# A change to a kernel

A Trainium2 kernel in Tile. Each change is traced through the code before it is run; then its result is given, and at the end why.

## The inputs

From the reference program:

~~~python
kernel_name = 'mk_decoder_postln_d1_seqx_r4_22a964'
~~~

The reference program's inputs, by name, type and shape:

~~~text
x: float32 [32, 256, 256]
ctx_1024: float32 [32, 120, 256]
L0_attn_latent_w: float32 [256, 72]
L0_attn_latent_b: float32 [72]
L0_attn_Wd_w: float32 [16, 256, 72]
L0_attn_Wd_b: float32 [16, 72]
L0_attn_out_w: float32 [1152, 256]
L0_attn_out_b: float32 [256]
L0_xattn_Wq: float32 [256, 16, 64]
L0_xattn_Wk: float32 [256, 16, 64]
L0_xattn_Wv: float32 [256, 16, 64]
L0_xattn_Wo: float32 [16, 64, 256]
L0_ffn_gate_w: float32 [16, 256]
L0_ffn_Wg: float32 [16, 512, 256]
L0_ffn_Wu: float32 [16, 512, 256]
L0_ffn_Wd: float32 [16, 256, 512]
L0_ffn_Ws_g: float32 [512, 256]
L0_ffn_Ws_u: float32 [512, 256]
L0_ffn_Ws_d: float32 [256, 512]
~~~

## The kernel

This version passes the check below. Parts that the changes do not touch are left out, as marked.

~~~python
from contextlib import ExitStack
import concourse.bass as bass
import concourse.tile as tile
from concourse import mybir
from concourse._compat import with_exitstack
from concourse.masks import make_identity
F32 = mybir.dt.float32
AF = mybir.ActivationFunctionType
ALU = mybir.AluOpType
AX = mybir.AxisListType
PSUM = bass.MemoryType.PSUM
P = 128
NEG = -1.0e30
EPS = 1e-5
@with_exitstack
def decoder_kernel(
    ctx: ExitStack,
    tc: tile.TileContext,
    x: bass.AP,
    ctxT: bass.AP,
    latent_w: bass.AP,
    latent_b: bass.AP,
# ... lines 23 to 38 left out
):
    nc = tc.nc
    B, T, C = x.shape
    S2 = ctxT.shape[2]
    L = latent_w.shape[1]
    H = wd_w.shape[1] // L
    DH = wq.shape[1] // H
    E, _, F = wg.shape
    CAP = int(T * 2.0 / E)
    TC = T // P
    DC = C // P
    FC = F // P
    HG = 4
    NG = H // HG
    ZC = H * L // P
    QC = H * DH // P
    HB = min(16, B)
    BG = P // E
    BQ = P // CAP
    NBK = HB // BQ
    SBK = BG // BQ
    XW = C + E
    LM = 64
    LR = L - LM
    KB = 32
    RB = P // KB
    QW = P // BQ
    QSCALE = 1.0 / float(C // H) ** 0.5
    XSCALE = float(DH) ** -0.5
    assert TC == 2 and DC == 2 and B % HB == 0 and HB % BG == 0
    assert LR * NG == 32 and HG == 4 and DH == 64 and ZC == H * LM // P + 1 and QC == 2 * HG
    assert CAP == 32 and BG * E == P and BG % BQ == 0 and HB * CAP <= 512 and NBK == 4
    const = ctx.enter_context(tc.tile_pool(name="const", bufs=1))
    dram = ctx.enter_context(tc.tile_pool(name="dram", bufs=1, space=bass.MemoryType.DRAM))
    keep = ctx.enter_context(tc.tile_pool(name="keep", bufs=1))
    ps = ctx.enter_context(tc.tile_pool(name="ps", bufs=2, space=PSUM))
    ident = const.tile([P, P], F32, name="ident")
    make_identity(nc, ident)
    mask = const.tile([P, 3 * P], F32, name="mask")
# ... lines 78 to 87 left out
    for r in range(RB):
        rows = slice(r * KB, (r + 1) * KB)
        own = mask[rows, 2 * P :]
        if r:
            nc.gpsimd.memset(own[:, 0 : r * KB], NEG)
        nc.gpsimd.tensor_copy(own[:, rows], mask[rows, rows])
    rows_i = const.tile([P, 1], mybir.dt.int32, name="rows_i")
    nc.gpsimd.iota(rows_i, pattern=[[0, 1]], base=0, channel_multiplier=1)
# ... lines 96 to 98 left out
    row0 = const.tile([P, 1], F32, name="row0")
    nc.vector.tensor_copy(row0, rows_i)
    nc.vector.tensor_scalar(row0, row0, float(T), None, ALU.mult)
    mhalf = const.tile([P, TC], F32, name="mhalf")
    nc.gpsimd.memset(mhalf, -0.5)
    warm = const.tile([P, 1], F32, name="warm")
    cold = ps.tile([P, 512], F32, tag="l", bufs=2, name="cold")
    def warm_up(n):
        for _ in range(n):
            nc.tensor.matmul(cold[:, 0:P], ident, ident, start=True, stop=True)
    BUFS = {"l": 2, "r": 6}
    def bank(tag, shape, name):
        n = 1
        for s in shape[1:]:
            n *= s
        t = ps.tile([P, 512], F32, tag=tag, bufs=BUFS[tag], name=name)[: shape[0], :n]
        if len(shape) == 3:
            t = t.rearrange("p (a b) -> p a b", a=shape[1])
        return t
    def urgent():
        return tc.high_priority(offset=600)
    def moments(pool, r, name):
        n = r.shape[1]
        mv = pool.tile([P, n, 2], F32, tag="mv", bufs=2, name=f"mv_{name}")
        rstd = pool.tile([P, n], F32, tag="rstd", bufs=2, name=f"rstd_{name}")
        with urgent():
            st = pool.tile([P, n, 6], F32, tag="st", bufs=2, name=f"st_{name}")
# ... lines 126 to 132 left out
    def normalised(dst, r, mv, rstd):
        with urgent():
            for t in range(r.shape[1]):
                nc.vector.tensor_scalar(
                    dst[:, t, :],
                    r[:, t, :],
                    mv[:, t, 0:1],
                    rstd[:, t : t + 1],
                    ALU.subtract,
                    ALU.mult,
                )
    def layernorm(pool, dst, r, name):
        normalised(dst, r, *moments(pool, r, name))
    def transposed(dst, src, name):
        turned = bank("r", [P, DC, T], name)
        for d in range(DC):
            for t in range(TC):
                nc.tensor.transpose(
                    turned[:, d, t * P : (t + 1) * P], src[t][:, d * P : (d + 1) * P], ident
                )
        with urgent():
            nc.vector.tensor_copy(dst, turned)
    def project(acc, pairs):
        n = len(pairs)
        for i, (lhsT, rhs) in enumerate(pairs):
            nc.tensor.matmul(acc, lhsT, rhs, start=(i == 0), stop=(i == n - 1))
    scs = [keep.tile([P, TC, BG, E], F32, name=f"sc_{g}") for g in range(B // BG)]
    offs = [keep.tile([P, SBK, E], mybir.dt.int32, name=f"offs_{g}") for g in range(B // BG)]
    xrows = [dram.tile([BQ * T, XW], F32, tag=f"rows{k}", name=f"rows_{k}") for k in range(B // BQ)]
    acc = [dram.tile([BQ * T, C], F32, tag=f"acc{k}", name=f"acc_{k}") for k in range(B // BQ)]
    x2ts = [dram.tile([P, DC, 2, T], F32, tag=f"x2t{k}", name=f"x2t_{k}") for k in range(B // 2)]
    def block_rows(s):
        return slice((s % BQ) * T, (s % BQ + 1) * T)
    cross_pools = ExitStack()
    cw = cross_pools.enter_context(tc.tile_pool(name="cw", bufs=1))
    ap = cross_pools.enter_context(tc.tile_pool(name="ca", bufs=2))
    score_pools = ExitStack()
    kp = score_pools.enter_context(tc.tile_pool(name="kw", bufs=1, side="right"))
    self_pools = ExitStack()
    wp = self_pools.enter_context(tc.tile_pool(name="sw", bufs=1))
    sp = self_pools.enter_context(tc.tile_pool(name="sa", bufs=2))
    LW = LM + HG * LR
    lat_sb = kp.tile([P, DC, LW], F32, name="lat_sb")
    latb = wp.tile([LW, 1], F32, name="latb")
    outb = wp.tile([P, C], F32, name="outb")
    wd_sb = kp.tile([P, DC, H * L], F32, name="wd_sb")
    wdb_sb = wp.tile([L, H], F32, name="wdb_sb")
    wdbs = wp.tile([P, ZC], F32, name="wdbs")
    ow_sb = wp.tile([P, ZC, C], F32, name="ow_sb")
    wq_sb = cw.tile([P, DC, H * DH], F32, name="wq_sb")
    wk_sb = kp.tile([P, DC, H * DH], F32, name="wk_sb")
    wv_sb = kp.tile([P, DC, H * DH], F32, name="wv_sb")
    wo_sb = cw.tile([P, QC, C], F32, name="wo_sb")
    gw_sb = cw.tile([P, DC, QW], F32, name="gw_sb")
    kr = kp.tile([P, NG, T], F32, name="kr")
    nc.gpsimd.memset(kr, 0.0)
    nc.gpsimd.memset(gw_sb, 0.0)
    xsms = [[cw.tile([P, HG, P], F32, name=f"xsm_{o}_{k}") for k in range(2)] for o in range(2)]
# ... lines 191 to 195 left out
    def first_weights():
# ... lines 197 to 199 left out
        by_part = wd_w.rearrange("(c p) n -> p c n", p=P)
        for part in (slice(0, HG * L), slice(HG * L, H * L)):
            nc.sync.dma_start(out=raw[:, :, part], in_=by_part[:, :, part])
        nc.scalar.dma_start(out=latb[0:L], in_=latent_b.unsqueeze(1))
        for j in range(1, HG):
            nc.scalar.dma_start(
                out=latb[LM + j * LR : LM + (j + 1) * LR], in_=latent_b[LM:].unsqueeze(1)
            )
        nc.scalar.dma_start(out=wdb_sb, in_=wd_b)
        nc.scalar.activation(warm, mhalf[:, 0:1], AF.Exp)
        by_column = wd_b[LM:, :].rearrange("l (g j o) -> j (l g) o", j=HG, o=1)
        for j in range(HG):
            nc.sync.dma_start(
                out=wdbs[j * 32 : (j + 1) * 32, ZC - 1 : ZC], in_=by_column[j]
            )
        nc.vector.tensor_copy(
            lat_sb[:, :, L:].rearrange("p c (j l) -> p c j l", l=LR),
            lat_sb[:, :, LM:L].unsqueeze(2).to_broadcast([P, DC, HG - 1, LR]),
        )
        load(1)
        nc.sync.dma_start(out=outb, in_=out_b.partition_broadcast(P))
    def pack(copy, g):
        at = slice(2 * g * P, 2 * (g + 1) * P)
        copy(
            wd_sb[:, :, at].rearrange("p c (h l) -> p c h l", l=LM),
            by_head[:, :, g * HG : (g + 1) * HG, 0:LM],
        )
    def order_first():
        for odd in range(2):
            nc.vector.tensor_scalar(
                wdbs[odd * LM : (odd + 1) * LM, 0 : H // 2],
                wdb_sb[0:LM, :].rearrange("l (c two) -> l c two", two=2)[:, :, odd],
                QSCALE,
                None,
                ALU.mult,
            )
        pack(nc.vector.tensor_copy, 0)
    def order_others():
        nc.vector.tensor_scalar(
            wdbs[:, ZC - 1 : ZC], wdbs[:, ZC - 1 : ZC], QSCALE, None, ALU.mult
        )
        for d in range(DC):
            nc.vector.tensor_copy(
                wd_sb[:, d, H * LM :].rearrange("p (j l g) -> p j l g", j=HG, l=LR),
                by_head[:, d, :, LM:].rearrange("p (g j) l -> p j l g", j=HG),
            )
        for g in range(1, NG):
            pack(nc.gpsimd.tensor_copy, g)
    def load_weights(pairs):
        for t, w in pairs:
            nc.sync.dma_start(out=t, in_=w.rearrange("(c p) n -> p c n", p=P))
    def out_weights(part):
        by_pair = out_w.rearrange("(c two l) d -> two l c d", two=2, l=L)
        nc.sync.dma_start(
            out=ow_sb[part * LM : (part + 1) * LM, 0 : ZC - 1, :], in_=by_pair[part, 0:LM]
        )
        for h in range(part * H // 2, (part + 1) * H // 2):
            lo = h * LR
            nc.sync.dma_start(
                out=ow_sb[lo : lo + LR, ZC - 1, :], in_=out_w[h * L + LM : (h + 1) * L, :]
            )
    states = [{} for _ in range(B)]
    pairs = [{} for _ in range(B // 2)]
    def load(s):
        st = states[s]
        st["nm"] = f"{s}"
        st["x"] = sp.tile([P, TC, C], F32, tag="x", bufs=3, name=f"x_{s}")
        nc.sync.dma_start(out=st["x"], in_=x[s].rearrange("(t p) d -> p t d", p=P))
        st["xb"] = sp.tile([P, C], F32, tag="xb", bufs=1, name=f"xb_{s}")
        for r in range(RB):
            t0 = T - (r + 1) * KB
            nc.sync.dma_start(out=st["xb"][r * KB : (r + 1) * KB, :], in_=x[s, t0 : t0 + KB, :])
    def load_context(m):
        pairs[m] = {"c": ap.tile([P, DC, 2, S2], F32, tag="c", bufs=2, name=f"c_{m}")}
        both_rows = ctxT[2 * m : 2 * m + 2].rearrange("s (c p) k -> p c s k", p=P)
        for c in range(DC):
            nc.sync.dma_start(out=pairs[m]["c"][:, c], in_=both_rows[:, c])
    def turn_x(s):
        st = states[s]
        st["xT"] = sp.tile([P, DC, T], F32, tag="xT", name=f"xT_{st['nm']}")
        transposed(st["xT"], (st["x"][:, 0, :], st["xb"]), f"pxT_{st['nm']}")
    def add_bias(s):
        st = states[s]
        for t in range(TC):
            nc.gpsimd.tensor_tensor(st["x"][:, t, :], st["x"][:, t, :], outb, ALU.add)
    def keys(s):
        st = states[s]
        pk = bank("r", [LW, T], f"pk_{st['nm']}")
        project(pk, [(lat_sb[:, c, :], st["xT"][:, c, :]) for c in range(DC)])
        st["kT"] = sp.tile([LW, T], F32, tag="kT", name=f"kT_{st['nm']}")
        st["kD"] = sp.tile([P, T], F32, tag="kD", name=f"kD_{st['nm']}")
        with urgent():
            nc.scalar.activation(st["kT"], pk, AF.Identity, bias=latb)
            nc.vector.tensor_scalar(st["kD"][LM:], pk[0:LM], latb[0:LM], None, ALU.add)
    def place_keys(s):
        for g in range(NG):
            nc.sync.dma_start(out=kr[g::NG, g, :], in_=states[s]["kT"][LM:, :])
    def values(s):
        st = states[s]
        pv = bank("r", [P, TC, L], f"pv_{st['nm']}")
        for t in range(TC):
            nc.tensor.transpose(
                pv[:, t, :], st["kT"][0:L, t * P : (t + 1) * P], ident[:L, :L]
            )
        v = sp.tile([P, TC, L], F32, tag="v", bufs=1, name=f"v_{st['nm']}")
        with urgent():
            nc.vector.tensor_copy(v, pv)
        st["v"] = dram.tile([P, TC, L], F32, tag="vd", bufs=2, name=f"vd_{st['nm']}")
        nc.sync.dma_start(out=st["v"], in_=v)
    def place_values(s):
        vals = states[s]["vals"] = sp.tile([P, RB, TC, L], F32, tag="vals", name=f"vals_{s}")
        by_block = states[s]["v"].rearrange("(b i) t l -> i b (t l)", i=KB)
        for r in range(RB):
            nc.sync.dma_start(
                out=vals[r * KB : (r + 1) * KB].rearrange("i b t l -> i b (t l)"),
                in_=by_block,
            )
    def query_rest(s):
        st = states[s]
        pq = bank("r", [P, T], f"pq8_{st['nm']}")
        w0 = (ZC - 1) * P
        project(pq, [(wd_sb[:, d, w0 : w0 + P], st["xT"][:, d, :]) for d in range(DC)])
        st["q8"] = sp.tile([P, T], F32, tag="q8", name=f"q8_{st['nm']}")
        with urgent():
            nc.scalar.activation(
                st["q8"], pq, AF.Identity, bias=wdbs[:, ZC - 1 : ZC], scale=QSCALE
            )
    def queries(s, g):
        st = states[s]
        q = sp.tile([P, 2, T], F32, tag="qT", bufs=2, name=f"qT_{st['nm']}_{g}")
        st["qT", g] = q
        c0 = 2 * g
        pq = bank("r", [P, 2, T], f"pq_{st['nm']}_{g}")
        for a in range(2):
            w0 = (c0 + a) * P
            project(
                pq[:, a, :],
                [(wd_sb[:, d, w0 : w0 + P], st["xT"][:, d, :]) for d in range(DC)],
            )
        with urgent():
            for a in range(2):
                nc.scalar.activation(
                    q[:, a, :],
                    pq[:, a, :],
                    AF.Identity,
                    bias=wdbs[:, c0 + a : c0 + a + 1],
                    scale=QSCALE,
                )
    SEG = (slice(0, P), slice(P, 3 * P))
    def scores(s, g):
        st = states[s]
        nm = f"{st['nm']}_{g}"
        pS = [bank("r", [P, 3 * P], f"pS_{nm}_{j}") for j in range(HG)]
        wide = range(TC - 1, -1, -1)
        for t in wide:
            for j in range(HG):
                rows = slice(j * 32, (j + 1) * 32)
                nc.tensor.matmul(
                    pS[j][:, SEG[t]],
                    st["q8"][rows, t * P : (t + 1) * P],
                    kr[rows, g, 0 : (t + 1) * P],
                    start=(t == TC - 1),
                    stop=False,
                )
        for a in range(2):
            for t in wide:
                for odd in range(2):
                    rows = slice(odd * LM, (odd + 1) * LM)
                    k = st["kD"] if odd else st["kT"]
                    nc.tensor.matmul(
                        pS[2 * a + odd][:, SEG[t]],
                        st["qT", g][rows, a, t * P : (t + 1) * P],
                        k[rows, 0 : (t + 1) * P],
                        start=False,
                        stop=(t == 0),
                    )
        sm = sp.tile([P, HG, 3 * P], F32, tag="sm", bufs=2, name=f"sm_{nm}")
        for j in range(HG):
            nc.vector.tensor_tensor(sm[:, j, :], pS[j], mask, ALU.add)
        st["sm", g] = sm
    def peaks(src, n, nm):
        nmax = ap.tile([P, n], F32, tag="nmax", bufs=8, name=f"nmax_{nm}")
        nc.vector.tensor_reduce(nmax, src, AX.X, ALU.max, negate=True)
        return nmax
    def exponentials(dst, src, nmax, nm):
        n = src.shape[1]
        rs = ap.tile([P, n, 1], F32, tag="rs", bufs=8, name=f"rs_{nm}")
        for a in range(n):
            nc.scalar.activation(
                dst[:, a, :],
                src[:, a, :],
                AF.Exp,
                bias=nmax[:, a : a + 1],
                accum_out=rs[:, a, :],
            )
        return rs
    def divide(dst, rs):
        nc.vector.reciprocal(rs, rs)
        nc.gpsimd.tensor_tensor(dst, dst, rs.to_broadcast(list(dst.shape)), ALU.mult)
    def peak(s, g):
        st = states[s]
        for t in range(TC):
            st["max", g, t] = peaks(st["sm", g][:, :, SEG[t]], HG, f"{st['nm']}_{g}_{t}")
    def ex(s, g, t):
        st = states[s]
        block = st["sm", g][:, :, SEG[t]]
        st["rs", g, t] = exponentials(block, block, st["max", g, t], f"{st['nm']}_{g}_{t}")
    def over(s, g, t):
        st = states[s]
        divide(st["sm", g][:, :, SEG[t]], st["rs", g, t])
    def weights(s, g):
        peak(s, g)
        for t in range(TC):
            ex(s, g, t)
            over(s, g, t)
    HH = H // 2
    def turn(s, g, t):
        st = states[s]
        k = g % 2
        if k == 0:
            st["d", t] = sp.tile(
                [P, (t + 1) * RB, HH, KB], F32, tag=f"d{t}", bufs=1, name=f"d_{s}_{g}_{t}"
            )
        nc.vector.transpose(
            st["d", t][:, :, k * HG : (k + 1) * HG, :].rearrange("p b h i -> p h b i"),
            st["sm", g][:, :, SEG[t]].rearrange("p h (b i) -> p h b i", i=KB),
        )
    def turns(s, g):
        for t in range(TC):
            turn(s, g, t)
    def keys_of(r):
        first = [(0, b, (b, 0)) for b in range(r + 1)]
        second = [(1, b, (b, 0)) for b in range(RB)]
        return first + second + [(1, RB + b, (b, 1)) for b in range(r, RB)]
    def weigh(s, half):
        st = states[s]
        pzs = [bank("r", [L, TC, HH * KB], f"pz_{st['nm']}_{half}_{r}") for r in range(RB)]
        steps = [keys_of(r) for r in range(RB)]
        for i in range(len(steps[0])):
            for r in range(RB):
                t, b, at = steps[r][i]
                rows = slice(r * KB, (r + 1) * KB)
                nc.tensor.matmul(
                    pzs[r][:, t, :],
                    st["vals"][rows, at[0], at[1], :],
                    st["d", t][rows, b].rearrange("p h i -> p (h i)"),
                    start=(i == 0),
                    stop=(i == len(steps[0]) - 1),
                )
        z = sp.tile([L, HH, T], F32, tag="z", bufs=1, name=f"z_{st['nm']}_{half}")
        blocks_of = z.rearrange("p h (b i) -> p b h i", i=KB)
        for r in range(RB):
            dst = blocks_of[:, r : 2 * RB - r : 2 * RB - 1 - 2 * r, :, :]
            src = pzs[r].rearrange("p t (h i) -> p t h i", i=KB)
            with urgent():
                if r % 2:
                    nc.vector.tensor_copy(dst, src)
                else:
                    nc.scalar.copy(dst, src)
        if half == 0:
            st["zT"] = sp.tile([P, ZC, T], F32, tag="zT", bufs=1, name=f"zT_{st['nm']}")
        rest = dram.tile([HH, LR, T], F32, tag=f"rest{half}", bufs=2, name=f"rest_{s}_{half}")
        nc.sync.dma_start(out=rest.rearrange("h l q -> l h q"), in_=z[LM:, :, :])
        for odd in range(2):
            nc.sync.dma_start(
                out=st["zT"][odd * LM : (odd + 1) * LM, half * HG : (half + 1) * HG, :],
                in_=z[0:LM, odd::2, :],
            )
        nc.sync.dma_start(
            out=st["zT"][half * LM : (half + 1) * LM, ZC - 1, :],
            in_=rest.rearrange("h l q -> (h l) q"),
        )
    def latent_out(s):
        st = states[s]
        po = bank("r", [P, TC, C], f"po_{st['nm']}")
        for t in range(TC):
            project(
                po[:, t, :],
                [(st["zT"][:, c, t * P : (t + 1) * P], ow_sb[:, c, :]) for c in range(ZC)],
            )
        r1 = ap.tile([P, TC, C], F32, tag="r", bufs=1, name=f"r1_{st['nm']}")
        with urgent():
            nc.vector.tensor_tensor(r1, po, st["x"], ALU.add)
        st["r1"] = r1
    def moments_x1(s):
        st = states[s]
        st["m1"] = moments(ap, st["r1"], f"1_{st['nm']}")
    def norm_x1(s):
        st = states[s]
        st["x1"] = ap.tile([P, TC, C], F32, tag="x1", name=f"x1_{st['nm']}")
        normalised(st["x1"], st["r1"], *st["m1"])
    def turn_x1(s):
        st = states[s]
        st["x1T"] = ap.tile([P, DC, T], F32, tag="xnT", bufs=1, name=f"x1T_{st['nm']}")
        transposed(st["x1T"], [st["x1"][:, t, :] for t in range(TC)], f"px1T_{st['nm']}")
    def cross_keys(m, n, chunks=(0, 2)):
        pair = pairs[m]
        if 0 in chunks:
            pair["kxT", 4 * n] = ap.tile(
                [P, 4, 2, S2], F32, tag=f"kxT{n}", bufs=1, name=f"kxT_{m}_{n}"
            )
        kxT = pair["kxT", 4 * n]
        for c in chunks:
            pkx = bank("r", [P, 2, 2 * S2], f"pkx_{m}_{n}_{c}")
            for a in range(2):
                w0 = (4 * n + c + a) * P
                project(
                    pkx[:, a, :],
                    [
                        (
                            wk_sb[:, d, w0 : w0 + P],
                            pair["c"][:, d].rearrange("p s k -> p (s k)"),
                        )
                        for d in range(DC)
                    ],
                )
            with urgent():
                nc.scalar.copy(kxT[:, c : c + 2].rearrange("p a s k -> p a (s k)"), pkx)
    def cross_values(s, n):
        st = states[s]
        c = pairs[s // 2]["c"][:, :, s % 2, :]
        if n == 0:
            st["vx"] = ap.tile([S2, H, DH], F32, tag="vx", bufs=2, name=f"vx_{st['nm']}")
# ... lines 523 to 532 left out
    def cross_queries(s, c0, c):
        st = states[s]
        if c == 0:
            st["qxT", c0] = ap.tile([P, HG, T], F32, tag="qxT", name=f"qxT_{st['nm']}_{c0}")
        pqx = bank("r", [P, 2, T], f"pqx_{st['nm']}_{c0 + c}")
        for a in range(2):
            w0 = (c0 + c + a) * P
            project(
                pqx[:, a, :],
                [(wq_sb[:, d, w0 : w0 + P], st["x1T"][:, d, :]) for d in range(DC)],
            )
        with urgent():
            nc.scalar.mul(st["qxT", c0][:, c : c + 2, :], pqx, XSCALE)
    def cross_scores(s, c0, t):
        st = states[s]
        nm = f"{st['nm']}_{c0}_{t}"
        pLs = [bank("l", [P, HG, S2], f"pL_{nm}_{odd}") for odd in range(2)]
        for j in range(HG):
            for odd in range(2):
                rows = slice(odd * DH, (odd + 1) * DH)
                nc.tensor.matmul(
                    pLs[odd][:, j, :],
                    st["qxT", c0][rows, j, t * P : (t + 1) * P],
                    pairs[s // 2]["kxT", c0][rows, j, s % 2, :],
                    start=True,
                    stop=True,
                )
        st["pL", c0, t] = pLs
    def cross_peak(s, c0, t):
        st = states[s]
        for odd in range(2):
            st["xmax", odd] = peaks(
                st["pL", c0, t][odd], HG, f"x{st['nm']}_{c0}_{t}_{odd}"
            )
    def cross_ex(s, c0, t, odd):
        st = states[s]
        nm = f"x{st['nm']}_{c0}_{t}_{odd}"
        sm = xsms[odd][t]
        st["xrs", odd] = exponentials(sm[:, :, 0:S2], st["pL", c0, t][odd], st["xmax", odd], nm)
        st["xsm", c0, t, odd] = sm
    def cross_over(s, c0, t, odd):
        st = states[s]
        divide(st["xsm", c0, t, odd][:, :, 0:S2], st["xrs", odd])
    def cross_weights(s, c0, t):
        cross_peak(s, c0, t)
        for odd in range(2):
            cross_ex(s, c0, t, odd)
            cross_over(s, c0, t, odd)
    def by_keys(s, c0, t):
        st = states[s]
        if ("xpt", c0) not in st:
            st["xpt", c0] = ap.tile(
                [P, TC * RB, 2 * HG, KB], F32, tag="xpt", bufs=1, name=f"xpt_{st['nm']}_{c0}"
            )
        return st["xpt", c0][:, t * RB : (t + 1) * RB, :, :]
    def cross_turn(s, c0, t, odd):
        st = states[s]
# ... lines 590 to 592 left out
        for j in range(HG):
            nc.tensor.transpose(pT[:, j, :], st["xsm", c0, t, odd][:, j, 0:S2], ident)
        src = pT.rearrange("p h (r i) -> p r h i", i=KB)
        with urgent():
            if odd:
                nc.scalar.copy(dst, src)
            else:
                nc.vector.tensor_copy(dst, src)
    def cross_spread(s, c0, t, odd):
        st = states[s]
        nm = f"{st['nm']}_{c0}_{t}"
        if odd == 0:
            st["xb"] = ap.tile([P, RB, 2 * HG, KB], F32, tag="xblk", bufs=1, name=f"xb_{nm}")
# ... lines 606 to 612 left out
        blocks_of = dram.tile([P, RB * n], F32, tag="xblk", bufs=4, name=f"xd_{nm}")
# ... lines 614 to 618 left out
    def cross_weigh(s, c0):
        st = states[s]
        if c0 == 0:
            st["cxT"] = ap.tile([P, QC, T], F32, tag="cxT", bufs=1, name=f"cxT_{st['nm']}")
        for j0 in range(0, HG, 2):
            pc = bank("r", [P, 2, T], f"pc_{st['nm']}_{c0}_{j0}")
            for a in range(2):
                for odd in range(2):
                    nc.tensor.matmul(
                        pc[odd * DH : (odd + 1) * DH, a, :],
                        st["vx"][:, 2 * (c0 + j0 + a) + odd, :],
                        st["xpt", c0][0:S2, :, odd * HG + j0 + a, :],
                        start=True,
                        stop=True,
                    )
            dst = st["cxT"][:, c0 + j0 : c0 + j0 + 2, :]
            with urgent():
                if j0:
                    nc.scalar.copy(dst, pc)
                else:
                    nc.vector.tensor_copy(dst, pc)
    def cross_out(s):
        st = states[s]
        po2 = bank("r", [P, TC, C], f"po2_{st['nm']}")
        for t in range(TC):
            project(
                po2[:, t, :],
                [(st["cxT"][:, c, t * P : (t + 1) * P], wo_sb[:, c, :]) for c in range(QC)],
            )
        r2 = ap.tile([P, TC, C], F32, tag="r", bufs=1, name=f"r2_{st['nm']}")
        with urgent():
            nc.vector.tensor_tensor(r2, po2, st["x1"], ALU.add)
        st["r2"] = r2
    def moments_x2(s):
        st = states[s]
        st["m2"] = moments(ap, st["r2"], f"2_{st['nm']}")
    def norm_x2(s):
        st = states[s]
        st["x2"] = ap.tile([P, TC, C], F32, tag="x2", bufs=1, name=f"x2_{st['nm']}")
        normalised(st["x2"], st["r2"], *st["m2"])
    def store_x2(s):
        st = states[s]
        rows = xrows[s // BQ][block_rows(s), 0:C]
        nc.sync.dma_start(out=rows.rearrange("(t p) d -> p t d", p=P), in_=st["x2"])
        sums = acc[s // BQ][block_rows(s), :]
        nc.sync.dma_start(out=sums.rearrange("(t p) d -> p t d", p=P), in_=st["x2"])
    def turn_x2(s):
        st = states[s]
        b, i = divmod(s, BQ)
        if i == 0:
            blocks[b] = ap.tile([P, DC, BQ, T], F32, tag="x2T", bufs=1, name=f"x2T_{b}")
        x2T = blocks[b][:, :, i, :]
        transposed(x2T, [st["x2"][:, t, :] for t in range(TC)], f"px2T_{st['nm']}")
        nc.sync.dma_start(out=x2ts[s // 2][:, :, s % 2, :], in_=x2T)
        states[s] = {}
    def route(b):
        pg = bank("r", [P, T], f"pg_{b}")
        for d in range(DC):
            for i in range(BQ):
                nc.tensor.matmul(
                    pg[i * QW : (i + 1) * QW, :],
                    gw_sb[:, d, :],
# ... lines 681 to 684 left out
        gT = ap.tile([P, T], F32, tag="gT", bufs=1, name=f"gT_{b}")
# ... lines 686 to 688 left out
    def score(b):
        pg = bank("r", [P, TC * BQ, QW], f"pgT_{b}")
        gT = blocks.pop(b)
        for t in range(TC):
            nc.tensor.transpose(
                pg[:, t * BQ : (t + 1) * BQ, :].rearrange("p i e -> p (i e)"),
                gT[:, t * P : (t + 1) * P],
                ident,
            )
        n = TC * BQ
        logits = pg[:, :, 0:E]
        gmax = ap.tile([P, n], F32, tag="gmax", bufs=1, name=f"gmax_{b}")
        ge = ap.tile([P, n, E], F32, tag="gexp", bufs=1, name=f"gexp_{b}")
        gsum = ap.tile([P, n, 1], F32, tag="gsum", bufs=1, name=f"gsum_{b}")
        nc.vector.tensor_reduce(gmax, logits, AX.X, ALU.max, negate=True)
        nc.vector.tensor_tensor(
            ge, logits, gmax.unsqueeze(2).to_broadcast([P, n, E]), ALU.add
        )
        nc.scalar.activation(ge, ge, AF.Exp)
        nc.vector.tensor_reduce(gsum.rearrange("p n o -> p (n o)"), ge, AX.X, ALU.add)
        nc.vector.reciprocal(gsum, gsum)
        g, i0 = b // SBK, b % SBK * BQ
        for t in range(TC):
            sc = scs[g][:, t, i0 : i0 + BQ, :]
            half = slice(t * BQ, (t + 1) * BQ)
            nc.vector.tensor_tensor(
                sc, ge[:, half, :], gsum[:, half, :].to_broadcast([P, BQ, E]), ALU.mult
            )
            rows = xrows[b][:, C:].rearrange("(i t p) e -> t p i e", t=TC, p=P)
            nc.sync.dma_start(out=rows[t], in_=sc)
    def select(g):
        sc = scs[g]
        pst = bank("r", [P, T], f"pst_{g}")
        for t in range(TC):
            nc.tensor.transpose(
                pst[:, t * P : (t + 1) * P], sc[:, t].rearrange("p b e -> p (b e)"), ident
            )
        left = ap.tile([P, T], F32, tag="left", bufs=1, name=f"left_{g}")
        with urgent():
            nc.vector.tensor_copy(left, pst)
        idx = ap.tile([P, CAP], mybir.dt.uint32, tag="idx", bufs=1, name=f"idx_{g}")
        ats[g] = left, idx
    def choose(g, k):
        left, idx = ats[g]
        best = ap.tile([P, 8], F32, tag="best", name=f"best_{g}_{k}")
        nc.vector.max(best, left)
        nc.vector.max_index(idx[:, k * 8 : (k + 1) * 8], best, left)
        if k < CAP // 8 - 1:
            nc.vector.match_replace(out=left, in_to_replace=best, in_values=left, imm_value=-1.0)
            return
        at = ap.tile([P, CAP], F32, tag="at", bufs=2, name=f"at_{g}")
        nc.vector.tensor_copy(at, idx)
        nc.vector.tensor_scalar(at, at, row0, None, ALU.add)
        ats[g] = at
    def place(g):
        pat = bank("r", [CAP, BG, E], f"pat_{g}")
        nc.tensor.transpose(pat.rearrange("c b e -> c (b e)"), ats.pop(g), ident)
        for q in range(BQ):
            for k in range(SBK):
                nc.vector.tensor_copy(
                    offs[g][q * CAP : (q + 1) * CAP, k, :], pat[:, k * BQ + q, :]
                )
    ats = {}
    blocks = {}
    def run(step, s, *args):
        if 0 <= s < B:
            step(s, *args)
    def routed(n):
        return 3 <= n < B and (n - 2) % BQ == 0
    def both(step, s, *args):
        for odd in range(2):
            run(step, s, *args, odd)
    def select_or_place(n):
        if n - 3 >= BG and (n - 3) % BG == 0:
            place((n - 3) // BG - 1)
        if n - 3 >= 0 and (n - 2) % BG == 0:
            select((n - 3) // BG)
    def first_round():
        scores(0, 0)
        queries(0, 1)
        turn_x(1)
        queries(0, 2)
        keys(1)
        weights(0, 0)
        scores(0, 1)
        query_rest(1)
        cross_keys(0, 0)
        turns(0, 0)
        weights(0, 1)
        out_weights(0)
        scores(0, 2)
        queries(0, 3)
        turns(0, 1)
        weights(0, 2)
        load_weights([(wv_sb, wv)])
        out_weights(1)
        queries(1, 0)
        cross_keys(0, 1)
        weigh(0, 0)
        scores(0, 3)
        turns(0, 2)
        place_keys(1)
        add_bias(0)
        add_bias(1)
        values(1)
        weights(0, 3)
        place_values(1)
        load_weights([(wq_sb, wq), (wo_sb, wo), (gw_sb[:, :, 0:E], gate_w)])
        turns(0, 3)
    def first_half(n):
        odd = n % 2 and n > 1
        run(load, n + 1)
        scores(n, 0)
        run(cross_scores, n - 2, 4, 0)
        run(moments_x2, n - 3)
        run(cross_values, n - 1, 0)
        peak(n, 0)
        if n == 1:
            queries(1, 1)
        run(norm_x2, n - 3)
        run(store_x2, n - 3)
        ex(n, 0, 0)
        run(cross_peak, n - 2, 4, 0)
        if n != 1:
            queries(n, 1)
        over(n, 0, 0)
        if odd:
            run(cross_values, n - 1, 1)
        ex(n, 0, 1)
        if odd:
            cross_keys(n // 2, 0, (0,))
        over(n, 0, 1)
        run(turn_x2, n - 3)
        run(cross_ex, n - 2, 4, 0, 0)
        run(cross_over, n - 2, 4, 0, 0)
        weigh(n - 1, 1)
        if routed(n):
            route((n - 3) // BQ)
        turn(n, 0, 0)
        run(cross_weigh, n - 2, 0)
        run(cross_ex, n - 2, 4, 0, 1)
        run(cross_over, n - 2, 4, 0, 1)
        best_of(n, 0)
        scores(n, 1)
        run(cross_scores, n - 2, 4, 1)
        peak(n, 1)
        ex(n, 1, 0)
        ex(n, 1, 1)
        run(cross_peak, n - 2, 4, 1)
        over(n, 1, 0)
        turn(n, 0, 1)
        over(n, 1, 1)
        run(cross_ex, n - 2, 4, 1, 0)
        run(cross_ex, n - 2, 4, 1, 1)
        turn(n, 1, 0)
        both(cross_spread, n - 2, 4, 0)
        run(cross_over, n - 2, 4, 1, 0)
        latent_out(n - 1)
        moments_x1(n - 1)
        run(cross_over, n - 2, 4, 1, 1)
        run(turn_x, n + 1)
        queries(n, 2)
        if odd:
            cross_keys(n // 2, 0, (2,))
        else:
            run(cross_values, n - 1, 1)
        norm_x1(n - 1)
        turn_x1(n - 1)
        run(keys, n + 1)
        if routed(n):
            score((n - 3) // BQ)
        if n % 2 == 0 and 2 <= n < B - 2:
            load_context(n // 2 + 1)
        turn(n, 1, 1)
        cross_queries(n - 1, 0, 0)
        both(cross_spread, n - 2, 4, 1)
        cross_queries(n - 1, 0, 2)
        best_of(n, 1)
    def second_half(n):
        odd = n % 2 and n > 1
        scores(n, 2)
        cross_scores(n - 1, 0, 0)
        cross_queries(n - 1, 4, 0)
        peak(n, 2)
        ex(n, 2, 0)
        cross_peak(n - 1, 0, 0)
        over(n, 2, 0)
        cross_queries(n - 1, 4, 2)
        ex(n, 2, 1)
        if odd:
            cross_keys(n // 2, 1, (0,))
        queries(n, 3)
        over(n, 2, 1)
        run(add_bias, n + 1)
        cross_ex(n - 1, 0, 0, 0)
        cross_over(n - 1, 0, 0, 0)
        cross_ex(n - 1, 0, 0, 1)
        best_of(n, 2)
        weigh(n, 0)
        cross_over(n - 1, 0, 0, 1)
        turn(n, 2, 0)
        run(cross_weigh, n - 2, 4)
        turn(n, 2, 1)
        scores(n, 3)
        cross_scores(n - 1, 0, 1)
        run(queries, n + 1, 0)
        peak(n, 3)
        ex(n, 3, 0)
        run(place_keys, n + 1)
        both(cross_spread, n - 1, 0, 0)
        cross_peak(n - 1, 0, 1)
        run(query_rest, n + 1)
        over(n, 3, 0)
        ex(n, 3, 1)
        if odd:
            cross_keys(n // 2, 1, (2,))
        run(values, n + 1)
        run(place_values, n + 1)
        over(n, 3, 1)
        cross_ex(n - 1, 0, 1, 0)
        turn(n, 3, 0)
        cross_over(n - 1, 0, 1, 0)
        cross_ex(n - 1, 0, 1, 1)
        best_of(n, 3)
        turn(n, 3, 1)
        cross_over(n - 1, 0, 1, 1)
        both(cross_spread, n - 1, 0, 1)
        run(cross_out, n - 2)
        select_or_place(n)
    def best_of(n, k):
        if n - 3 >= BG and (n - 3) % BG == 0:
            choose((n - 3) // BG - 1, k)
    last = B - 1
    def last_scores():
        scores(last, 2)
        cross_scores(last - 1, 0, 0)
        cross_queries(last - 1, 4, 0)
        weights(last, 2)
        cross_queries(last - 1, 4, 2)
        cross_keys(last // 2, 1)
        queries(last, 3)
        cross_weights(last - 1, 0, 0)
        cross_values(last, 0)
        weigh(last, 0)
        cross_weigh(last - 2, 4)
        scores(last, 3)
        cross_scores(last - 1, 0, 1)
        turns(last, 2)
        weights(last, 3)
        both(cross_turn, last - 1, 0, 0)
        cross_weights(last - 1, 0, 1)
        cross_values(last, 1)
    def last_weights():
        fill(1)
        turns(last, 3)
        finish_cross(last - 2)
        cross_scores(last - 1, 4, 0)
        both(cross_turn, last - 1, 0, 1)
        cross_weights(last - 1, 4, 0)
        fill(1)
        weigh(last, 1)
        cross_weigh(last - 1, 0)
        turn_x2(last - 2)
        latent_out(last)
        moments_x1(last)
        norm_x1(last)
    def finish_cross(s):
        cross_out(s)
        moments_x2(s)
        norm_x2(s)
        store_x2(s)
    every = {getattr(mybir.EngineType, n) for n in ("PE", "SP", "DVE", "Activation", "Pool")}
    with tc.manual_schedule(engines=every):
        warm_up(5)
        load(0)
        first_weights()
        turn_x(0)
        order_first()
        warm_up(3)
        keys(0)
        queries(0, 0)
        place_keys(0)
        order_others()
        query_rest(0)
        load_weights([(wk_sb, wk)])
        load_context(0)
        values(0)
        place_values(0)
        load_context(1)
    by_hand = {mybir.EngineType.PE, mybir.EngineType.Activation}
    with tc.manual_schedule(engines={*by_hand, mybir.EngineType.SP}):
        first_round()
    with tc.manual_schedule(engines={*by_hand, mybir.EngineType.DVE, mybir.EngineType.Pool}):
        for n in range(1, last):
            first_half(n)
            second_half(n)
        first_half(last)
    with tc.manual_schedule(engines=by_hand):
        last_scores()
    score_pools.close()
    expert_pools = ExitStack()
    ep = expert_pools.enter_context(tc.tile_pool(name="fe", bufs=2, side="right"))
    cols = HB * CAP
    assert cols == 2 * T
    class Expert:
        def __init__(self, part, e):
            self.e = e
            self.nm = f"{part}_{e}"
            self.blocks = range(part * NBK, (part + 1) * NBK)
        def rows(self, b):
            at = offs[b // SBK][:, b % SBK, self.e : self.e + 1]
            return bass.IndirectOffsetOnAxis(ap=at, axis=0)
        def load(self):
            e = self.e
            self.wg = ep.tile([P, DC, F], F32, tag="wg", name=f"wg_{self.nm}")
            nc.sync.dma_start(out=self.wg, in_=wg[e].rearrange("(c p) f -> p c f", p=P))
            self.wu = ep.tile([P, DC, F], F32, tag="wu", name=f"wu_{self.nm}")
            nc.sync.dma_start(out=self.wu, in_=wu[e].rearrange("(c p) f -> p c f", p=P))
        def gather(self):
            self.xe = ep.tile([P, NBK, XW], F32, tag="xe", bufs=3, name=f"xe_{self.nm}")
            for k, b in enumerate(self.blocks):
                nc.gpsimd.indirect_dma_start(
                    out=self.xe[:, k, :], out_offset=None, in_=xrows[b], in_offset=self.rows(b)
                )
        def load_down(self):
            self.wd = fp.tile([P, FC, C], F32, tag="wd", name=f"wd_{self.nm}")
            nc.sync.dma_start(out=self.wd, in_=wd[self.e].rearrange("(c p) d -> p c d", p=P))
        def turn(self):
            self.xT = fp.tile([P, DC, cols], F32, tag="xeT", bufs=3, name=f"xeT_{self.nm}")
            for d in range(DC):
                px = bank("r", [P, cols], f"px_{self.nm}_{d}")
                for k in range(NBK):
                    nc.tensor.transpose(
                        px[:, k * P : (k + 1) * P], self.xe[:, k, d * P : (d + 1) * P], ident
                    )
                with urgent():
                    if d % 2:
                        nc.scalar.copy(self.xT[:, d, :], px)
                    else:
                        nc.vector.tensor_copy(self.xT[:, d, :], px)
        def begin(self):
            pass
        def down(self, k0):
            k0 *= 2
            eo = fp.tile([P, 2, C], F32, tag="eo", bufs=4, name=f"eo_{self.nm}_{k0}")
            pd = bank("r", [P, 2, C], f"pd_{self.nm}_{k0}")
            for k in range(2):
                tok = slice((k0 + k) * P, (k0 + k + 1) * P)
                project(pd[:, k, :], [(self.hT[:, j, tok], self.wd[:, j, :]) for j in range(FC)])
            for k in range(2):
                score = self.xe[:, k0 + k, C + self.e : C + self.e + 1]
                if k % 2:
                    nc.scalar.activation(eo[:, k, :], pd[:, k, :], AF.Copy, scale=score)
                else:
                    nc.vector.tensor_scalar(eo[:, k, :], pd[:, k, :], score, None, ALU.mult)
            for k in range(2):
                b = self.blocks[k0 + k]
                nc.gpsimd.indirect_dma_start(
                    out=acc[b],
                    out_offset=self.rows(b),
                    in_=eo[:, k, :],
                    in_offset=None,
                    compute_op=ALU.add,
                )
    class Shared:
        def __init__(self, pair):
            self.pair = pair
            self.nm = f"s{pair}"
        def load(self):
            if self.pair == 0:
                nc.sync.dma_start(out=wsg_sb, in_=ws_g.rearrange("(c p) f -> p c f", p=P))
                nc.sync.dma_start(out=wsu_sb, in_=ws_u.rearrange("(c p) f -> p c f", p=P))
            self.wg, self.wu, self.wd = wsg_sb, wsu_sb, wsd_sb
        def gather(self):
            self.xT = fp.tile([P, DC, cols], F32, tag="xeT", bufs=3, name=f"fx2T_{self.nm}")
            nc.sync.dma_start(out=self.xT, in_=x2ts[self.pair].rearrange("p c i t -> p c (i t)"))
        def load_down(self):
            if self.pair == 0:
                nc.sync.dma_start(out=wsd_sb, in_=ws_d.rearrange("(c p) d -> p c d", p=P))
        def turn(self):
            pass
        def begin(self):
            self.backs = []
            for s in (2 * self.pair, 2 * self.pair + 1):
                back = fp.tile([P, TC, C], F32, tag="back", bufs=4, name=f"back_{s}")
                rows = acc[s // BQ][block_rows(s), :]
                nc.sync.dma_start(out=back, in_=rows.rearrange("(t p) d -> p t d", p=P))
                self.backs.append(back)
        def down(self, i):
            s = 2 * self.pair + i
            back = self.backs[i]
            rows = out[s].rearrange("(t p) d -> p t d", p=P)
            parts = [slice(0, TC)] if s < B - 1 else [slice(t, t + 1) for t in range(TC)]
            for part in parts:
                tokens = range(part.start, part.stop)
                po = bank("r", [P, len(tokens), C], f"pfo_{s}_{part.start}")
                for k, t in enumerate(tokens):
                    tok = slice(i * T + t * P, i * T + (t + 1) * P)
                    project(
                        po[:, k, :], [(self.hT[:, j, tok], self.wd[:, j, :]) for j in range(FC)]
                    )
                half = back[:, part, :]
                nc.vector.tensor_tensor(half, po, half, ALU.add)
                layernorm(fp, half, half, f"3_{s}_{part.start}")
                nc.sync.dma_start(out=rows[:, part, :], in_=half)
    def gated(unit):
        unit.hT = fp.tile([P, FC, cols], F32, tag="hT", bufs=1, name=f"hT_{unit.nm}")
        for j in range(FC):
            f = slice(j * P, (j + 1) * P)
            pg = bank("r", [P, cols], f"pg_{unit.nm}_{j}")
            project(pg, [(unit.wg[:, d, f], unit.xT[:, d, :]) for d in range(DC)])
# ... lines 1100 to 1102 left out
            gl = fp.tile([P, cols], F32, tag="gl", name=f"gl_{unit.nm}_{j}")
# ... lines 1104 to 1106 left out
    def feed_forward():
        units = []
        for part in range(B // HB):
            units += [Expert(part, e) for e in range(E)]
            units += [Shared(pair) for pair in range(part * HB // 2, (part + 1) * HB // 2)]
        for unit in units[0:2]:
            unit.load()
# ... lines 1114 to 1120 left out
        yield
        for u, unit in enumerate(units):
            unit.begin()
            yield from gated(unit)
# ... lines 1125 to 1135 left out
    def fill(stretches):
        for _ in range(stretches):
            next(work)
# ... lines 1139 to 1143 left out
    fw = expert_pools.enter_context(tc.tile_pool(name="fw", bufs=1))
    fp = expert_pools.enter_context(tc.tile_pool(name="fp", bufs=2))
    wsg_sb = fw.tile([P, DC, F], F32, name="wsg_sb")
    wsu_sb = fw.tile([P, DC, F], F32, name="wsu_sb")
    wsd_sb = fw.tile([P, FC, C], F32, name="wsd_sb")
    with tc.manual_schedule(engines=pinned):
# ... lines 1150 to 1155 left out
        fill(1)
        cross_queries(last, 0, 0)
        cross_queries(last, 0, 2)
        cross_queries(last, 4, 0)
        cross_queries(last, 4, 2)
        cross_scores(last, 0, 0)
        cross_weights(last, 0, 0)
# ... lines 1163 to 1203 left out
def kernel(**inputs):
# ... lines 1205 to 1210 left out
    C = a["x"].shape[2]
# ... lines 1212 to 1231 left out
    }
    nc = _bacc.Bacc("TRN2", target_bir_lowering=False, num_devices=1)
    arrays, args = {}, []
    for name, v in laid_out.items():
        v = _np.ascontiguousarray(v)
        arrays[f"in_{name}_dram"] = v
        args.append(
            nc.dram_tensor(
# ... lines 1240 to 1242 left out
    args.append(
        nc.dram_tensor("out_0_dram", a["x"].shape, _mybir.dt.float32, kind="ExternalOutput").ap()
# ... lines 1245 to 1250 left out
~~~

## The check

Each version is built for the chip and then run in the instruction-level simulator with its race detector on. The run must end, and the outputs must be finite and agree with the reference within bounds. A version can fail by a data race, a semaphore race, a deadlock, NaN or inf, wrong values, a read of memory that it has not written, or a refusal by the build. The simulator fills memory that was never written with NaN and refuses most reads of bytes that still belong to an earlier tile. Tile gives a tile its slot at its first write; tiles of one tag take their slots in the order in which the code first writes them, while other ready work may be reordered; a deadlock over slots is found when the kernel is built. The race detector takes semaphore waits and drains, with what follows from them, as order. Queue order serves between TensorE's matmuls and transposes, except in the row-tile case below; on another engine it does not order a compute instruction's write after an earlier compute instruction's read, whatever the distance. It also counts as data races, when nothing orders them, two engines on one PSUM bank and 32-partition quadrant, reads included; two matmuls from different row tiles of one tiling mode into one bank and quadrant; and two Pool instructions in which different Q7 cores both read or both write the same 16 partitions, the cores being counted from each operand's start partition. A wait on an engine's compute instruction covers its earlier compute instructions. Most reads of SBUF or PSUM bytes last written under another tensor's name are refused, padding included.

## Change 1, to the kernel above

~~~diff
--- before.py
+++ after.py
@@ -346,33 +346,37 @@
                     scale=QSCALE,
                 )
     SEG = (slice(0, P), slice(P, 3 * P))
-    def scores(s, g):
+    def scores(s, g, halves_first=False):
         st = states[s]
         nm = f"{st['nm']}_{g}"
         pS = [bank("r", [P, 3 * P], f"pS_{nm}_{j}") for j in range(HG)]
         wide = range(TC - 1, -1, -1)
-        for t in wide:
-            for j in range(HG):
-                rows = slice(j * 32, (j + 1) * 32)
-                nc.tensor.matmul(
-                    pS[j][:, SEG[t]],
-                    st["q8"][rows, t * P : (t + 1) * P],
-                    kr[rows, g, 0 : (t + 1) * P],
-                    start=(t == TC - 1),
-                    stop=False,
-                )
-        for a in range(2):
+        def quarters(first):
             for t in wide:
-                for odd in range(2):
-                    rows = slice(odd * LM, (odd + 1) * LM)
-                    k = st["kD"] if odd else st["kT"]
+                for j in range(HG):
+                    rows = slice(j * 32, (j + 1) * 32)
                     nc.tensor.matmul(
-                        pS[2 * a + odd][:, SEG[t]],
-                        st["qT", g][rows, a, t * P : (t + 1) * P],
-                        k[rows, 0 : (t + 1) * P],
-                        start=False,
-                        stop=(t == 0),
+                        pS[j][:, SEG[t]],
+                        st["q8"][rows, t * P : (t + 1) * P],
+                        kr[rows, g, 0 : (t + 1) * P],
+                        start=(first and t == TC - 1),
+                        stop=(not first and t == 0),
                     )
+        def halves(first):
+            for a in range(2):
+                for t in wide:
+                    for odd in range(2):
+                        rows = slice(odd * LM, (odd + 1) * LM)
+                        k = st["kD"] if odd else st["kT"]
+                        nc.tensor.matmul(
+                            pS[2 * a + odd][:, SEG[t]],
+                            st["qT", g][rows, a, t * P : (t + 1) * P],
+                            k[rows, 0 : (t + 1) * P],
+                            start=(first and t == TC - 1),
+                            stop=(not first and t == 0),
+                        )
+        for i, part in enumerate((halves, quarters) if halves_first else (quarters, halves)):
+            part(i == 0)
         sm = sp.tile([P, HG, 3 * P], F32, tag="sm", bufs=2, name=f"sm_{nm}")
         for j in range(HG):
             nc.vector.tensor_tensor(sm[:, j, :], pS[j], mask, ALU.add)
@@ -764,7 +768,7 @@
         if n - 3 >= 0 and (n - 2) % BG == 0:
             select((n - 3) // BG)
     def first_round():
-        scores(0, 0)
+        scores(0, 0, halves_first=True)
         queries(0, 1)
         turn_x(1)
         queries(0, 2)
@@ -784,21 +788,21 @@
         out_weights(1)
         queries(1, 0)
         cross_keys(0, 1)
-        weigh(0, 0)
+        turns(0, 2)
         scores(0, 3)
-        turns(0, 2)
         place_keys(1)
         add_bias(0)
         add_bias(1)
         values(1)
         weights(0, 3)
+        weigh(0, 0)
         place_values(1)
         load_weights([(wq_sb, wq), (wo_sb, wo), (gw_sb[:, :, 0:E], gate_w)])
         turns(0, 3)
     def first_half(n):
         odd = n % 2 and n > 1
         run(load, n + 1)
-        scores(n, 0)
+        scores(n, 0, halves_first=(n == 1))
         run(cross_scores, n - 2, 4, 0)
         run(moments_x2, n - 3)
         run(cross_values, n - 1, 0)
@@ -843,11 +847,14 @@
         turn(n, 1, 0)
         both(cross_spread, n - 2, 4, 0)
         run(cross_over, n - 2, 4, 1, 0)
+        if n == 1:
+            queries(n, 2)
         latent_out(n - 1)
         moments_x1(n - 1)
         run(cross_over, n - 2, 4, 1, 1)
         run(turn_x, n + 1)
-        queries(n, 2)
+        if n != 1:
+            queries(n, 2)
         if odd:
             cross_keys(n // 2, 0, (2,))
         else:
@@ -873,7 +880,8 @@
         ex(n, 2, 0)
         cross_peak(n - 1, 0, 0)
         over(n, 2, 0)
-        cross_queries(n - 1, 4, 2)
+        if n != 1:
+            cross_queries(n - 1, 4, 2)
         ex(n, 2, 1)
         if odd:
             cross_keys(n // 2, 1, (0,))
@@ -914,6 +922,8 @@
         cross_over(n - 1, 0, 1, 1)
         both(cross_spread, n - 1, 0, 1)
         run(cross_out, n - 2)
+        if n == 1:
+            cross_queries(n - 1, 4, 2)
         select_or_place(n)
     def best_of(n, k):
         if n - 3 >= BG and (n - 3) % BG == 0:
~~~

### Trace

1. The diff, in order.
- `scores` gets `halves_first`. The two matmul groups become `quarters` and `halves`, with `start`/`stop` computed from `first`. Touches the four `pS` banks (tag "r"), `q8`, `kr`, `qT`, `kT`, `kD`.
- `first_round`: `scores(0, 0, halves_first=True)`.
- `first_round`: `turns(0, 2)` moves ahead of `scores(0, 3)`, and `weigh(0, 0)` moves from before it to after `weights(0, 3)`. Touches tags "d0", "d1", "sm", "z", "zT", "rest0" and the "r" banks.
- `first_half`: `scores(n, 0, halves_first=(n == 1))`.
- `first_half(1)`: `queries(1, 2)` moves ahead of `latent_out(0)`. Touches tag "qT" and a bank.
- `second_half(1)`: `cross_queries(0, 4, 2)` moves to the end. Touches `qxT`, `x1T` and a bank.

2. Accumulation flags in `scores`. Each `pS[j]` has its own bank, with 384 fp32 = 1536 B in use. With halves first, a=0 runs t=1 for odd 0 and 1 into `pS[0]` and `pS[1]`, columns 128..383, with `start=(first and t == TC - 1)` true. Then t=0 writes columns 0..127 with start false. Are those columns stale? The Trainium skill's PSUM page says a first matmul clears the written-bits of the whole 2 KiB bank in the quadrants written, and M=128 covers all four. Columns 0..127 therefore have clear bits and are overwritten. a=1 does the same for `pS[2]` and `pS[3]`. The quarters then run with start false, add onto set bits everywhere, and stop at t=0. The sum has the same terms as before. With the default order, the quarters' flags reduce to the old ones (`start` at t=1, no stop), and so do the halves' flags.

3. Row tiles in `scores`. Within `quarters`, bank j is fed only from rows 32j. Within `halves`, bank 2a+odd is fed only from rows 64·odd. No bank receives two row tiles of one mode. A bank does meet one tile of each mode, which is outside the checked case of one tiling mode.

4. Operands for halves first. `qT` of (0,0) comes from `queries(0, 0)` before `first_round`, and `queries(1, 0)` stays inside `first_round`, ahead of `first_half(1)`. `kT` and `kD` come from `keys(0)` and `keys(1)`. `kr` for block 1 comes from `place_keys(1)`, which is still after `scores(0, 3)` and before `scores(1, 0)`. All writers precede their readers.

5. The moved `turns(0, 2)`. Sizes first: `QC == 2 * HG` gives QC=8, so H=16, NG=4 and HH=8. `turn` contains `k = g % 2` and, for k=0, binds `st["d", t] = sp.tile([P, (t + 1) * RB, HH, KB], ..., tag=f"d{t}", bufs=1, ...)`. By hand:
- `turns(0, 0)` binds `d_0_0_0` and `d_0_0_1` and writes heads 0..3.
- `turns(0, 1)` has k=1, keeps the same tiles and writes heads 4..7.
- `turns(0, 2)` has k=0, rebinds both entries to `d_0_2_0` and `d_0_2_1`, and writes only `k * HG : (k + 1) * HG` = heads 0..3.
- `turns(0, 3)` has k=1 and fills heads 4..7 of the `d_0_2` tiles.

6. Which tile does `weigh(0, 0)` now read? The new order is `turns(0, 1)`, `weights(0, 2)`, ..., `turns(0, 2)`, `scores(0, 3)`, ..., `weights(0, 3)`, `weigh(0, 0)`, ..., `turns(0, 3)`. `weigh` takes its moving operand from `st["d", t][rows, b].rearrange("p h i -> p (h i)")`. The `half` argument selects only destinations, never the `d` tile. The lookup gives the `d_0_2` tiles, where `d_0_0` was intended. The operand spans all eight heads, 8·32 = 256 columns.

7. Were heads 4..7 written by then? First trip: i=0, r=0, `keys_of(0)[0]` = (0, 0, (0, 0)), which reads `d_0_2_0[0:32, 0, 0:8, :]`. Under that name only heads 0..3 exist, from `turn(0, 2, 0)`. Columns 128..255 have no writer traced before this read. For the middle trips (t=1) the same holds in `d_0_2_1`. For the last trip, r=0, i=8 reads `d_0_2_1` block 7, which is the same again.

8. Could free scheduling let `turns(0, 3)` run first? DVE is not in this stretch's manual set, but `turns(0, 3)` is traced after `weigh(0, 0)` and writes the tile that `weigh` reads. Tile tracks that write-after-read, so `turn(0, 3, t)` waits for the matmuls. The read precedes the missing writes on every schedule.

9. What do those bytes hold? "d0" and "d1" have bufs=1, so `d_0_2_t` takes the slot that `d_0_0_t` had. Heads 4..7 there were last written by `turns(0, 1)` under the name `d_0_0_t`. The check refuses a read of bytes last written under another tensor's name, so the read is refused before any value can be compared. The wrong heads in 0..3 would otherwise be a value fault, but it comes later.

10. Does the build deadlock earlier? `d_0_2` waits for the accessors of `d_0_0`. In the new order those are only the DVE writes of `turns(0, 0)` and `turns(0, 1)`, both earlier. `sm` has two slots: `sm(0,3)` takes the slot of `sm(0,1)`, whose last use is `turns(0, 1)`. `weigh(0, 0)` needs four of the six "r" banks, and the earlier `scores(0, 3)` and `values(1)` banks drain through DVE adds and copies that do not depend on it. `z` and `zT` have no earlier holder. No cycle appears.

11. `queries(1, 2)`. "qT" has two slots, and the third tile for block 1 takes that of `qT(1, 0)`, whose reader `scores(1, 0)` is earlier. Its reader `scores(1, 2)` comes in `second_half(1)`, so this closes.

12. `cross_queries(0, 4, 2)`. It fills `qxT` columns 4..7's second pair, first read by `cross_scores(0, 4, 0)` in `first_half(2)`, after the move. `x1T` has bufs=1, and `turn_x1(1)` comes later still. The two slots of "qxT" are first written at c=0, which did not move. Closed.

13. Weighing. The flag rework and the two late moves hold. The reorder around `weigh(0, 0)` makes it read half-written, rebound `d` tiles, and this is certain on every schedule. The forecast is a refused read of bytes in `d_0_2_t` heads 4..7 that still hold `d_0_0_t`, met in block 0's first `weigh`.

Verdict before the run: it reads memory that it has not written, or goes out of bounds (chance of passing: 3 in 100).

### Result

The version read memory that it had not written, or went out of bounds.

~~~text
RuntimeError: Attempt to read data for sbuf tensor d_0_2_0_503 (id: 77) accessed memory that's potentially conflicting with
  - d_0_0_0_388 (line 424, id: 63)
~~~

## Trying a fix

Steps 5 to 9 found it: `d_0_2_0` is read while part of its bytes still belongs to `d_0_0_0`. The repair must finish `weigh(0, 0)` before `turns(0, 2)` rebinds the pair. Moving only the turns keeps the change's later weighing on the hand-ordered TensorE queue.

~~~diff
--- before.py
+++ after.py
@@ -789,5 +789,4 @@
         queries(1, 0)
         cross_keys(0, 1)
-        turns(0, 2)
         scores(0, 3)
         place_keys(1)
@@ -797,4 +796,5 @@
         weights(0, 3)
         weigh(0, 0)
+        turns(0, 2)
         place_values(1)
         load_weights([(wq_sb, wq), (wo_sb, wo), (gw_sb[:, :, 0:E], gate_w)])
~~~

`weigh(0, 0)` now finds the `d_0_0` tiles with all eight heads written, and `turns(0, 2)` waits for its matmuls before taking their slots. `sm` for (0, 3) needs only the slot freed by `turns(0, 1)`, so the later turns close no cycle. The six "r" banks drain without them. What remains is a second fault in the flag rework or the two moves in block 1, which trace cleanly. Chance of passing: 90 in 100.

The patched version passed the check.

The run confirms that `weigh(0, 0)` ahead of `turns(0, 2)` removes the refused read and hides no second fault in the simulator; the patched version was not run on a chip. The patch cures the fault. It gives up the early `turns(0, 2)` before `scores(0, 3)`. Moving `weigh(0, 0)` ahead of that call instead would also complete the read first, at the price of the later weighing. No other hunk was tested alone.

## Why change 1 failed

The deciding rule is the check's refusal of bytes last written under another tensor's name, which `bufs=1` and the rebind at `k == 0` bring into play. Before the change, `weigh(0, 0)` stood ahead of `turns(0, 2)`, so every read of the first pair of tiles was traced before the rebind.

A chip would be harmed too (not run). By the code, heads 0..3 of the first half would be weighed with the softmax weights of heads 8..11, giving wrong output. Heads 4..7 would happen to carry the intended old bytes.

The trace in hindsight. Steps 5 to 9 decided it: the `k == 0` rebind, the absence of any selection of `d` tiles by `half`, and the heads not yet written under the new name. The simulator reached this read, so the build met no slot deadlock in the failing order, as step 10 expected. The patched version keeps `halves_first` and the moved `queries(1, 2)` and `cross_queries(0, 4, 2)`, and it passes. That supports steps 2, 11 and 12 in the simulator, and step 3, where quarter and half row tiles meet in one bank, only as far as the checker looks. The repair did not rest on left-out lines.

To carry over. When a call is moved past another that shares a Python dictionary entry, check which call rebinds the entry to a new tile, and whether every reader of the old tile is still issued before the rebind, and whether every slice that a later reader takes is first written under the new name.
